# A change to a kernel

A Trainium2 kernel in raw Bass. Each change is traced through the code before it is run; then its result is given, and at the end why.

## The inputs

From the reference program:

~~~python
kernel_name = 'mk_gnn_ffn_d1_gnn_r16_01e7d6'
~~~

The reference program's inputs, by name, type and shape:

~~~text
x: float32 [625, 512]
src: int32 [10625]
dst: int32 [10625]
L0_gnn_eps: float32 []
L0_gnn_W1: float32 [512, 1024]
L0_gnn_b1: float32 [1024]
L0_gnn_g1: float32 [1024]
L0_gnn_be1: float32 [1024]
L0_gnn_W2: float32 [1024, 512]
L0_gnn_b2: float32 [512]
L0_gnn_g2: float32 [512]
L0_gnn_be2: float32 [512]
L0_ffn_Wr: float32 [512, 64]
L0_ffn_sWg: float32 [2, 512, 512]
L0_ffn_sWu: float32 [2, 512, 512]
L0_ffn_sWd: float32 [2, 512, 512]
L0_ffn_Wg: float32 [64, 512, 512]
L0_ffn_Wu: float32 [64, 512, 512]
L0_ffn_Wd: float32 [64, 512, 512]
~~~

## The kernel

This version passes the check below. Parts that the changes do not touch are left out, as marked.

~~~python
import concourse.bass as bass
from concourse import mybir
from contextlib import ExitStack
f32 = mybir.dt.float32
f32r = mybir.dt.float32r
bf16 = mybir.dt.bfloat16
i16 = mybir.dt.int16
i32 = mybir.dt.int32
u32 = mybir.dt.uint32
ALU = mybir.AluOpType
ACT = mybir.ActivationFunctionType
AX = mybir.AxisListType
def gnn_moe_kernel(nc, x_in, src_in, dst_in, eps_in, W1, b1, g1, be1, W2, b2, g2, be2,
                   Wr, sWg, sWu, sWd, Wg, Wu, Wd, out):
    N, D = x_in.shape
    NE = src_in.shape[0]
    H = W1.shape[1]
    E = Wg.shape[0]
# ... lines 19 to 21 left out
    P = 125
    T = N // P
    C = NE // P
    assert N == T * P and NE == C * P and D == 512 and H == 2 * D and E == 64
    KD = D // 128
    KH = H // 128
# ... lines 28 to 37 left out
    NP = 2 * HALF
# ... lines 39 to 43 left out
    MAXOV = 64
# ... lines 45 to 63 left out
    with ctx:
# ... lines 65 to 95 left out
        ident = m("ident", [128, 128], f32)
# ... lines 97 to 99 left out
        before = m("before", [P, P], bf16)
# ... lines 101 to 103 left out
        pidx = m("pidx", [128, 1], f32)
# ... lines 105 to 118 left out
        negm = m("negm", [P, T], f32)
        st6 = m("st6", [128, T, 6], f32)
        mv = m("mv", [128, T, 2], f32)
        veps = m("veps", [128, T], f32)
        vroot = m("vroot", [128, T], f32)
        rstd = m("rstd", [128, T], f32)
# ... lines 125 to 136 left out
        wr_f = m("wr_f", [128, KD, E], f32)
        cntL = m("cntL", [E, 128], f32)
        numL = m("numL", [E, 128], f32)
        iotaAB = m("iotaAB", [128, 2, 128], f32)
        x_sb = rX.place("x_sb", [P, T, D], f32)
        h0 = rH0.place("h0", [P, T, D], f32)
        rH0.rewind()
        xn = rH0.place("xn", [P, T, D], f32)
# ... lines 145 to 153 left out
        z2 = rAT.place("z2", [128, KD, NP], f32)
        lg = rAT.place("lg", [P, T, E + 2], f32)
# ... lines 156 to 158 left out
        kcol = rAT.place("kcol", [E, 4], f32)
        st4 = rAT.place("st4", [P, T, KD, 6], f32)
# ... lines 161 to 169 left out
        hT = rHT.place("hT", [128, KD, NP], f32)
        rHT.rewind()
        xnT = rHT.place("xnT", [128, KD, N], f32)
# ... lines 173 to 202 left out
        sw = [rOh.place(f"sw{i}", [128, KD, 512], f32) for i in range(3)]
# ... lines 204 to 213 left out
        gate = rRt.place("gate", [P, T, E], f32)
# ... lines 215 to 218 left out
        gates = rRt.place("gates", [128, E, 2], f32)
        cntb = rRt.place("cntb", [128, E], f32)
        rOh.at += 0
# ... lines 222 to 228 stand in the diff
        x_tab = nc.dram_tensor("x_tab", [N, D], f32, kind="Internal").ap()
        def sem(name):
            return ctx.enter_context(nc.semaphore(name))
        s_edges, s_x, s_vec, s_eps, s_wr = (sem(n) for n in
                                            ("edges_in", "x_in", "vectors_in", "eps_in", "router_in"))
        s_w1 = [sem(f"w1_in{i}") for i in range(2)]
        s_w2 = [sem(f"w2_in{i}") for i in range(2)]
        s_sw = [sem(f"shared_in{i}") for i in range(3)]
        s_ring = [sem(f"ring_in{i}") for i in range(NR)]
        s_pre = sem("prefilled")
        s_cst = sem("constants")
        s_v = sem("vector_step")
        s_a = sem("scalar_step")
        s_edgef, s_touch, s_rank, s_code, s_sel, s_col, s_round = (sem(n) for n in (
            "edges_float", "groups_touched", "chunk_ranks", "edge_codes", "chunk_choice", "chosen_columns", "rounds"))
        s_vecT, s_sm, s_vis, s_atc, s_h0, s_hi, s_lo, s_nrm, s_xs = (sem(n) for n in (
            "vectors_T", "group_onehots", "group_visited", "aT_copied", "h0_ready", "h0_rounded", "h0_rest", "norm_ready",
            "extra_round"))
        s_agg, s_hrow, s_hrT, s_hT = (sem(n) for n in ("aggregated", "h_rows", "h_rows_T", "hT_ready"))
        s_xagg, s_xrow, s_xT, s_hadd = (sem(n) for n in ("extra_aggregated", "extra_rows", "extra_rows_T", "hT_added"))
        s_colm, s_rep = sem("columns_ready"), sem("columns_spread")
# ... lines 250 to 256 stand in the diff
        s_oneh, s_prep, s_idx = sem("slot_onehot"), sem("slot_product"), sem("index_ready")
        s_ids, s_gts = sem("first_row_products"), sem("first_gates_ready")
        s_perm, s_moved, s_sorted = (sem(n) for n in ("order_matrix", "order_product", "sorted"))
        s_ovc, s_ovB, s_ov = sem("extra_cols"), sem("extra_spread"), sem("extra_ready")
        s_lv = sem("extra_step")
        s_acc, s_acc0 = sem("base_sum"), sem("first_sum")
        s_sg, s_su, s_sd = sem("shared_gate"), sem("shared_up"), sem("shared_down")
        s_ssilu, s_smul, s_sy = sem("shared_silu"), sem("shared_h"), sem("shared_added")
        s_g, s_u, s_th, s_d, s_tx = (sem(n) for n in ("gate_product", "up_product", "h_T", "down_product", "x_T"))
        s_silu, s_mul, s_hc, s_y = (sem(n) for n in ("silu_done", "h_done", "hT_copied", "y_ready"))
        s_xg = [sem(f"x_gathered{i}") for i in range(NX)]
        s_xc = sem("xT_copied")
        s_go = sem("indirect_let_through")
        s_scat = sem("y_added")
        s_base = sem("base_added")
# ... lines 272 to 286 left out
        def pieces(i):
            r, j = items[i]
            return PIECES if r < 2 and j >= PARTED else 1
        uses = [sum(pieces(i) for i in range(s, len(items), NR)) for s in range(NR)]
        def slot_of(r, j):
            return item_of[r, j] % NR
        def landed(r, j):
            i = item_of[r, j]
            return 16 * sum(pieces(a) for a in range(i % NR, i + 1, NR))
# ... lines 296 to 299 left out
        unit_at = {0: units[GAP]}
        late = units[GAP + 1:]
        free = [j for j in range(FIXED, FIXED + E - LAST - NBIG) if j not in (SPREAD + 4, SPREAD + 5)]
# ... lines 303 to 308 stand in the diff
            sp.dma_start(dst_i[:], dst_in.rearrange("(c p) -> c p", p=P)).then_inc(s_edges, 16)
            sp.dma_start(src_i[:], src_in.rearrange("(c p) -> c p", p=P)).then_inc(s_edges, 16)
            for a, b in PARTS:
                sp.dma_start(x_sb[a:b, :, :], x_in.rearrange("(t p) d -> p t d", p=P)[a:b, :, :]).then_inc(s_x, 16)
            for i in range(2):
                sp.dma_start(w1[i][:], w1_of[i]).then_inc(s_w1[i], 16)
            for i in range(2):
                sp.dma_start(w2[i][:], w2_of[i]).then_inc(s_w2[i], 16)
            for r in range(3):
                sp.dma_start(sw[r][:], shared[r][0]).then_inc(s_sw[r], 16)
            done = (s_g, s_u, s_d)
            number = {j: j for j in range(FIXED)}
            for i, (r, j) in enumerate(items):
                if i == 4:
                    sp.wait_ge(s_hT, T)
                if i == 8:
                    sp.wait_ge(s_z, KH)
                if i == 10:
# ... lines 327 to 336 stand in the diff
                    r0, j0 = items[i - NR]
                    sp.wait_ge(done[r0], j0 + 1)
                if j not in number:
                    if j == FIXED:
                        sp.wait_ge(s_sorted, 1)
                    number[j] = sp.value_load(order[0:1, RANK[j]:RANK[j] + 1], min_val=0, max_val=E - 1)
                if r == 2 and CAPS[j] == BIG:
                    sp.dma_start(ring[i % NR][:].rearrange("p (h b) n -> p h b n", h=2),
                                 down_pairs[number[j]]).then_inc(s_ring[i % NR], 16)
                else:
                    n = KD // pieces(i)
                    for k in range(0, KD, n):
                        sp.dma_start(ring[i % NR][:, k:k + n, :],
                                     experts[r][number[j]][:, k:k + n, :]).then_inc(s_ring[i % NR], 16)
            sp.wait_ge(s_ov, 1)
            total = sp.value_load(ovrow[0:1, 2 * MAXOV:2 * MAXOV + 1], min_val=0, max_val=MAXOV)
            with sp.If(total > 0):
                with sp.Fori(0, total) as o:
                    e = sp.value_load(ovrow[0:1, bass.ds(o + MAXOV, 1)], min_val=0, max_val=E - 1)
                    sp.wait_ge(s_d, o + E)
                    for r in range(2):
                        sp.dma_start(ring[r][:], experts[r][e]).then_inc(s_ring[r], 16)
                    sp.dma_start(ring[2][:].rearrange("p (h b) n -> p h b n", h=2), down_pairs[e]).then_inc(s_ring[2], 16)
            sp.wait_ge(s_base, 32)
            sp.wait_ge(s_scat, 16 * E)
        @block.gpsimd
        def _(pool):
            g = nc.gpsimd
            imp = dict(allow_small_or_imprecise_dtypes=True)
            g.iota(grp_lo[:], pattern=[[G, NG]], base=0, channel_multiplier=0, **imp).then_inc(s_cst, 1)
            g.iota(grp_hi[:], pattern=[[G, NG]], base=G, channel_multiplier=0, **imp).then_inc(s_cst, 1)
            g.memset(before[:], 1.0).then_inc(s_cst, 1)
            pool.wait_ge(s_cst, 3)
            g.affine_select(out=before[:], in_=before[:], compare_op=ALU.is_gt, fill=0.0, base=0,
                            pattern=[[1, P]], channel_multiplier=-1).then_inc(s_cst, 1)
            g.memset(ones_b[:], 1.0).then_inc(s_cst, 1)
            g.iota(iota_u[:], pattern=[[1, U]], base=-int(FAR), channel_multiplier=0, **imp).then_inc(s_cst, 1)
            g.iota(grp_of[:], pattern=[[G, NG], [0, U]], base=0, channel_multiplier=0, **imp).then_inc(s_cst, 1)
            g.iota(iota_s[:], pattern=[[1, P]], base=-P, channel_multiplier=0).then_inc(s_cst, 1)
            g.iota(iota_m[:], pattern=[[0, U], [1000, T], [1, G]], base=1000, channel_multiplier=0).then_inc(s_cst, 1)
            g.iota(steps[:], pattern=[[U, XROUNDS]], base=U, channel_multiplier=0, **imp).then_inc(s_cst, 1)
            g.memset(ident[:], 0.0).then_inc(s_cst, 1)
            pool.wait_ge(s_cst, 11)
            g.affine_select(out=ident[:], in_=ident[:], compare_op=ALU.not_equal, fill=1.0, base=0,
                            pattern=[[-1, 128]], channel_multiplier=1).then_inc(s_cst, 1)
            g.iota(pidx[:], pattern=[[0, 1]], base=0, channel_multiplier=1, **imp).then_inc(s_cst, 1)
            g.memset(zrows[:], 0.0).then_inc(s_cst, 1)
            pool.wait_ge(s_cst, 14)
            full = N // 128
            rest = full * 128 + EVEN
            g.dma_start(out[0:full * 128, :].rearrange("(t p) d -> p t d", p=128),
                        zrows[:].unsqueeze(1).broadcast_to([128, full, D])).then_inc(s_pre, 16)
            g.dma_start(out[full * 128:rest, :], zrows[0:EVEN, :]).then_inc(s_pre, 16)
            g.dma_start(out[rest:N, :], zrows[0:N - rest, :]).then_inc(s_pre, 16)
            g.memset(ones_f[:], 1.0).then_inc(s_cst, 1)
            g.iota(iotaAB[:, 0, :], pattern=[[0, 2], [1, BIG]], base=-int(FAR), channel_multiplier=0,
                   **imp).then_inc(s_cst, 1)
            g.iota(iotaAB[:, 1, :], pattern=[[0, 4], [1, SMALL]], base=BIG - int(FAR), channel_multiplier=0,
                   **imp).then_inc(s_cst, 1)
            g.iota(ntok[:], pattern=[[P, T]], base=-2 * int(FAR), channel_multiplier=1, **imp).then_inc(s_cst, 1)
            g.iota(gid[:, :, :, 0], pattern=[[128, T], [0, E]], base=0, channel_multiplier=0, **imp).then_inc(s_cst, 1)
            g.iota(gid[:, :, :, 1], pattern=[[P - 128, T], [0, E]], base=0, channel_multiplier=1, **imp).then_inc(s_cst, 1)
# ... lines 399 to 439 left out
            total = pool.value_load(ovrow[0:1, 2 * MAXOV:2 * MAXOV + 1], min_val=0, max_val=MAXOV)
# ... lines 441 to 453 left out
        def _(act):
            sc = nc.scalar
            at = 0
            for v, k in ((b1, KH), (g1, KH), (be1, KH), (b2, KD), (g2, KD), (be2, KD)):
# ... lines 458 to 464 stand in the diff
                              ACT.Copy).then_inc(s_atc, 1)
                sc.activation(out_t[:, 4, :, :], ps[0:P, q + 1, 0:P].rearrange("p (t d) -> p t d", t=T),
                              ACT.Copy).then_inc(s_atc, 1)
# ... lines 468 to 472 left out
            def hT_copy(b):
                act.wait_ge(s_hrT, b + 1)
                sc.activation(hT[:, :, b * P:(b + 1) * P],
                              ps[:, 6 + b % 2, 0:KD * P].rearrange("p (k n) -> p k n", k=KD), ACT.Copy).then_inc(s_hT, 1)
            def spread(b):
                for g in range(b * GB, (b + 1) * GB):
                    if g >= NREP:
                        act.wait_ge(s_sm, g - NREP + 1)
                    sc.activation(rep[g % NREP][:], col_m[:, g * U:(g + 1) * U].unsqueeze(2).broadcast_to([P, U, P]),
                                  ACT.Copy).then_inc(s_rep, 1)
# ... lines 483 to 487 left out
            sc.activation(vroot[0:P, :], veps[0:P, :], ACT.Sqrt).then_inc(s_root, 1)
            act.wait_ge(s_nrm, 1)
            for t in range(T):
                sc.activation(h0_hi[:, t, :], x_sb[:, t, :], ACT.Identity, bias=negm[:, t:t + 1],
                              scale=rstd[0:P, t:t + 1]).then_inc(s_hi, 1)
                sc.activation(h0[:, t, :], x_sb[:, t, :], ACT.Identity, bias=negm[:, t:t + 1],
                              scale=rstd[0:P, t:t + 1]).then_inc(s_h0, 1)
# ... lines 495 to 516 left out
            def z_copy(i, dst, bias):
                act.wait_ge(s_z, i + 1)
                q = 2 * (i % 2)
                sc.activation(dst.rearrange("p (h n) -> p h n", h=2), ps[:, q:q + 2, 0:HALF], ACT.Identity,
                              bias=vcols[:, bias:bias + 1]).then_inc(s_zc, 1)
            act.wait_ge(s_vecT, 2)
            act.wait_ge(s_agg, T)
            z_copy(0, zb[:, 0, :], 0)
            for f in range(KH):
                act.wait_ge(s_var, 2 + f)
                sc.activation(vroot[:, 0:1], veps[:, 0:1], ACT.Sqrt).then_inc(s_root, 1)
                if f + 1 < KH:
                    if f >= 1:
                        act.wait_ge(s_r, f)
                    z_copy(f + 1, zb[:, (f + 1) % 2, :], f + 1)
# ... lines 532 to 569 stand in the diff
                              ACT.Silu).then_inc(s_ssilu, 1)
            def unit(e, n):
                if n < NGU:
                    shared_silu(e * NGU + n)
                if e + 1 < NS:
                    if n == NGU - 1:
                        act.dma_start(sw[0][:], shared[0][e + 1]).then_inc(s_sw[0], 16)
                    if n == NGU:
                        act.wait_ge(s_su, NGU * (e + 1))
                        act.dma_start(sw[1][:], shared[1][e + 1]).then_inc(s_sw[1], 16)
                    if n == NPIECE - 1:
                        act.wait_ge(s_sd, T * (e + 1))
                        act.dma_start(sw[2][:], shared[2][e + 1]).then_inc(s_sw[2], 16)
            def x_copy(j, h, rows):
# ... lines 584 to 586 left out
                sc.activation(xT[h][:, :, 0:rows], ps[:, 4, 0:KD * rows].rearrange("p (k n) -> p k n", k=KD),
                              ACT.Copy).then_inc(s_xc, 1)
            def silu(j, h, wide):
# ... lines 590 to 595 left out
                sc.activation(o, i, ACT.Silu).then_inc(s_silu, 1)
            def h_copy(j, wide):
                act.wait_ge(s_th, j + 1)
                sc.activation(hTj[:, 0:wide], ps[:, 2, 0:wide], ACT.Copy).then_inc(s_hc, 1)
# ... lines 600 to 634 left out
        def _(dve):
            v = nc.vector
            n_v = [0]
            def link(ins):
                n_v[0] += 1
                ins.then_inc(s_v, 1)
# ... lines 641 to 648 left out
            dve.wait_ge(s_cst, 2)
            link(v.tensor_scalar(touchf[:], grp_hi[:], cmin[:], None, ALU.is_gt))
            v.scalar_tensor_tensor(touch[:], grp_lo[:], cmax[:], touchf[:], ALU.is_le, ALU.mult).then_inc(s_touch, 1)
# ... lines 652 to 654 left out
            v.scalar_tensor_tensor(src_s[:], src_t[:], -float(P), srcf[:], ALU.mult, ALU.add).then_inc(s_code, 1)
            v.scalar_tensor_tensor(code_m[:], src_t[:], 1000.0, dstf[:], ALU.mult, ALU.add).then_inc(s_code, 1)
# ... lines 657 to 660 left out
            dve.wait_ge(s_cst, 7)
# ... lines 662 to 666 left out
            def group_onehots(g, slot, spread):
# ... lines 668 to 672 left out
                else:
                    last = v.tensor_tensor(one_m[slot][:], iota_m[:], col_m[:, c].unsqueeze(2).broadcast_to([P, U, P]),
# ... lines 675 to 685 left out
            dve.wait_ge(s_cst, 9)
            def newton(n, m_):
                link(v.reciprocal(rstd[0:m_, 0:n], vroot[0:m_, 0:n]))
                link(v.tensor_tensor(vtmp[0:m_, 0:n], rstd[0:m_, 0:n], rstd[0:m_, 0:n], ALU.mult))
# ... lines 690 to 696 stand in the diff
                link(v.memset(marks[:, T:T + 1], 0.0))
                for t in range(T):
                    v.bn_aggr(mv[0:P, t, :], st6[0:P, t, :] if pieces is None else
                              pieces[:, t, :, :].rearrange("p d s -> p (d s)"))
                link(v.memset(marks[:, T:T + 1], 0.0))
# ... lines 702 to 714 stand in the diff
            link(v.tensor_reduce(most[:, 0:1], ps[0:1, 6, 64:64 + NG], axis=AX.X, op=ALU.max))
            link(v.tensor_scalar(more[:], steps[:], most[:, 0:1], None, ALU.is_lt))
            link(v.tensor_reduce(most[:, 1:2], more[:], axis=AX.X, op=ALU.add))
# ... lines 718 to 724 stand in the diff
            def h_rows(b):
                dve.wait_ge(s_agg, b + 1)
                if b >= 2:
                    dve.wait_ge(s_hrT, b - 1)
                v.scalar_tensor_tensor(hrow[b % 2][:], h0[:, b, :], eps1[:], ps[0:P, 4 + b % 2, :], ALU.mult,
                                       ALU.add).then_inc(s_hrow, 1)
# ... lines 731 to 746 left out
            v.memset(hT[:, :, (T - 1) * P:NP], 0.0).then_inc(s_hadd, 1)
# ... lines 748 to 750 left out
            with dve.If(more_rounds > 0):
                with dve.Fori(0, more_rounds) as o:
# ... lines 753 to 758 left out
                    for b in range(T):
# ... lines 760 to 767 left out
                        block = hT[:, :, b * P:(b + 1) * P]
                        v.tensor_tensor(block, block, ps[:, 7, 0:KD * P].rearrange("p (k n) -> p k n", k=KD),
                                        ALU.add).then_inc(s_hadd, 1)
            dve.wait_ge(s_hadd, 1)
            dve.wait_ge(s_hrT, T)
            block = hT[:, :, (T - 1) * P:N]
# ... lines 774 to 779 stand in the diff
                link(v.bn_stats(st6[:, 1, :], z[:, HALF:N]))
                link(v.bn_aggr(mv[:, 0, :], st6[:, 0:2, :].rearrange("p a b -> p (a b)")))
                v.tensor_scalar(veps[:, 0:1], mv[:, 0, 1:2], EPS, None, ALU.add).then_inc(s_var, 1)
            def bn_scale(i, gam, bet):
                dve.wait_ge(s_root, i + 2)
                newton(1, 128)
                link(v.tensor_tensor(bscale[:, i:i + 1], rstd[:, 0:1], vcols[:, gam:gam + 1], ALU.mult))
                link(v.tensor_tensor(vtmp[:, 0:1], mv[:, 0, 0:1], bscale[:, i:i + 1], ALU.mult))
                v.tensor_tensor(bshift[:, i:i + 1], vcols[:, bet:bet + 1], vtmp[:, 0:1], ALU.subtract).then_inc(s_sc, 1)
            bn_stats_of(zb[:, 0, :], 0)
            for f in range(KH):
                bn_scale(f, KH + f, 2 * KH + f)
# ... lines 792 to 827 stand in the diff
                            ALU.subtract).then_inc(s_shift, 1)
            link(v.memset(top8[:, :, TOPK:8], NEG))
            for t in range(T):
                ins = v.match_replace(lmark[:, t, :], top8[:, t, :], lg[:, t, :], -NEG)
            link(ins)
            v.tensor_scalar(maskb[:], lmark[:, :, 0:E], 1.0e38, None, ALU.is_gt).then_inc(s_mask, 1)
            dve.wait_ge(s_mask, 1)
            link(v.tensor_scalar(unm[:], lmark[:, :, 0:E], 1.0e38, None, ALU.is_le))
            dve.wait_ge(s_cst, 20)
            left = lg[:, :, 0:E]
            def gates_of_all():
                dve.wait_ge(s_exp, 1)
                link(v.tensor_tensor(gate[:], gate[:], maskb[:], ALU.mult))
                link(v.tensor_reduce(rsum[:, 0, :], gate[:], axis=AX.X, op=ALU.add))
                link(v.reciprocal(rsum[:, 1, :], rsum[:, 0, :]))
                link(v.tensor_tensor(gate[:], gate[:], rsum[:, 1, :].unsqueeze(2).broadcast_to([P, T, E]), ALU.mult))
                link(v.tensor_copy(gid[:, :, :, 2], gate[:]))
                link(v.tensor_tensor(left, gate[:], gid[:, :, :, 2], ALU.subtract))
# ... lines 846 to 864 left out
            def slot_onehot(e):
# ... lines 866 to 870 left out
                v.tensor_tensor(onehot[e % 2][:].rearrange("p t a c -> p t (a c)")[:, :, 0:n],
                                iotaAB[0:P, :, :].rearrange("p a c -> p (a c)")[:, 0:n].unsqueeze(1).broadcast_to([P, T, n]),
                                slotv[:, :, at[e]].broadcast_to([P, T, n]), ALU.is_equal).then_inc(s_oneh, 1)
            def sort_keys():
                link(v.tensor_scalar(key[:], cntb[0:E, :], float(E), None, ALU.mult))
                link(v.memset(key[:, 0:FIXED], 1.0e6))
                link(v.scalar_tensor_tensor(key[:], iotaAB[0:E, 0, 0:E], -1.0, key[:], ALU.mult, ALU.add))
                link(v.tensor_tensor(keyd[:], key[:], ident[0:E, 0:E], ALU.mult))
                link(v.tensor_reduce(kcol[:, 0:1], keyd[:], axis=AX.X, op=ALU.add))
                link(v.tensor_scalar(keyd[:], key[:], kcol[:, 0:1], None, ALU.is_gt))
                link(v.tensor_reduce(kcol[:, 1:2], keyd[:], axis=AX.X, op=ALU.add))
                link(v.tensor_scalar(kcol[:, 1:2], kcol[:, 1:2], -FAR, None, ALU.add))
# ... lines 883 to 890 stand in the diff
                v.tensor_copy(orderB[:], ps[:, 6, E:2 * E])
                v.tensor_copy(cntS[:], ps[:, 6, 0:E]).then_inc(s_sorted, 1)
            rows = ps[:, 7, 0:16].rearrange("p (a c) -> p a c", a=2)
# ... lines 894 to 927 left out
            def extra_columns():
# ... lines 929 to 937 left out
                for r in range(3):
                    v.tensor_scalar(diag[:, r, :], ident[0:MAXOV, 0:MAXOV], ocol[:, r:r + 1], None,
                                    ALU.mult).then_inc(s_ovc, 1)
            def extra_rows():
# ... lines 942 to 945 left out
                v.tensor_copy(ovrow[:, 2 * MAXOV:2 * MAXOV + 1], incl[0:1, E - 1:E]).then_inc(s_ov, 1)
            def mult(j, h, ga, gb, wide):
# ... lines 948 to 952 left out
                last = v.scalar_tensor_tensor(o, o, ga, u, ALU.mult, ALU.mult)
                if wide > AW:
                    last = v.scalar_tensor_tensor(hs[h][:, AW:wide], hs[h][:, AW:wide], gb, ps[:, 1, AW:wide],
                                                  ALU.mult, ALU.mult)
                last.then_inc(s_mul, 1)
            def unit(e, n):
                if n < NGU:
# ... lines 960 to 964 left out
                    v.tensor_tensor(part, part, ps[:, 6, 0:PART[h]], ALU.mult).then_inc(s_smul, 1)
                else:
                    t = n - NGU
# ... lines 968 to 974 stand in the diff
            slot_onehot(0)
            first_indices(0)
            slot_onehot(1)
# ... lines 978 to 980 left out
            unit(*units[1])
            slot_onehot(2)
            first_gates(0)
# ... lines 984 to 989 stand in the diff
            sort_keys()
# ... lines 991 to 998 stand in the diff
                if j + AHEAD + 2 < E:
                    slot_onehot(j + AHEAD + 2)
                mult(j, j % 2, gates[:, j, 0:1], gates[:, j, 1:2], WIDE[j])
# ... lines 1002 to 1015 left out
            total = dve.value_load(ovrow[0:1, 2 * MAXOV:2 * MAXOV + 1], min_val=0, max_val=MAXOV)
            with dve.If(total > 0):
                with dve.Fori(0, total) as o:
# ... lines 1019 to 1027 left out
                    v.tensor_tensor(onehot[0][:, :, 0, :], iotaAB[0:P, 0:1, :].broadcast_to([P, T, 128]),
                                    lsv[:].unsqueeze(2).broadcast_to([P, T, 128]), ALU.is_equal).then_inc(s_oneh, 1)
# ... lines 1030 to 1036 left out
        def _(pe):
            t_ = nc.tensor
            pe.wait_ge(s_touch, 1)
            pe.wait_ge(s_cst, 5)
            t_.matmul(ps[0:C, 6, 0:NG], before[0:C, 0:C], touch[:], start=True, stop=True)
            t_.matmul(ps[:, 6, 64:64 + NG], ones_b[0:C, :], touch[:], start=True, stop=True).then_inc(s_rank, 1)
# ... lines 1043 to 1058 left out
            def aggregate(from_aT, bank, done):
# ... lines 1060 to 1063 left out
                last.then_inc(done, 1)
            def block_aggregate(b):
# ... lines 1066 to 1068 left out
                if b >= 2:
                    pe.wait_ge(s_hrow, b - 1)
                aggregate(aT[b % 2], 4 + b % 2, s_agg)
            def row_transposes(rows, bank, done):
                for k in range(KD):
                    last = t_.transpose(ps[:, bank, k * P:(k + 1) * P], rows[:, k * 128:(k + 1) * 128], ident[0:P, 0:P])
                last.then_inc(done, 1)
            def block_transposes(b):
                pe.wait_ge(s_hrow, b + 1)
# ... lines 1078 to 1086 left out
            pe.wait_ge(s_cst, 12)
            t_.transpose(ps[:, 7, 0:NVEC], vrows[:], ident[0:NVEC, 0:NVEC]).then_inc(s_vecT, 1)
            t_.matmul(ps[0:P, 7, 300:301], ones_row[:], eps_sb[:], start=True, stop=True).then_inc(s_vecT, 1)
# ... lines 1090 to 1101 left out
            with pe.If(more_rounds > 0):
                with pe.Fori(0, more_rounds) as o:
# ... lines 1104 to 1106 left out
                    for b in range(T):
# ... lines 1108 to 1112 left out
                        pe.wait_ge(s_hrow, T - 1)
                        pe.wait_ge(s_hadd, o * T + (b + 1))
                        aggregate(aT[1], 5, s_xagg)
                        pe.wait_ge(s_xrow, o * T + (b + 1))
                        row_transposes(hrow[1], 7, s_xT)
                pe.wait_ge(s_hadd, more_rounds * T + 1)
# ... lines 1119 to 1124 stand in the diff
                if f % 4 == 0:
                    pe.wait_ge(s_w1[buf], 16)
                if f >= 2:
                    pe.wait_ge(s_zc, f - 1)
                q = 2 * (f % 2)
                col = (f % 4) * 128
                for k in range(KD):
                    for h in range(2):
                        last = t_.matmul(ps[:, q + h, 0:HALF], w1[buf][:, k, col:col + 128], halves(hT, k)[h],
                                         start=(k == 0), stop=(k == KD - 1))
                last.then_inc(s_z, 1)
            def z2_product(d, ks):
                q = 2 * (d % 2)
                col = d * 128
                for k in ks:
                    if d == 0:
                        if k % KD == 0:
                            pe.wait_ge(s_w2[k // KD], 16)
                        pe.wait_ge(s_r, k + 1)
                    for h in range(2):
                        last = t_.matmul(ps[:, q + h, 0:HALF], w2[k // KD][:, k % KD, col:col + 128], halves(r1, k)[h],
                                         start=(k == 0), stop=(k == KH - 1))
# ... lines 1147 to 1158 stand in the diff
            z2_product(0, range(0, KH - 2))
            pe.wait_ge(s_zc, KH)
# ... lines 1161 to 1201 stand in the diff
                for t in range(T):
                    for s in range(t + 1):
                        t_.matmul(ps[0:P, 7, t * E:(t + 1) * E], before[:] if s == t else ones_b[:, 0:P],
                                  maskb[:, s, :], start=(s == 0), stop=(s == t))
                for s in range(T):
                    last = t_.matmul(ps[:, 7, T * E:(T + 1) * E], ones_b[:], maskb[:, s, :], start=(s == 0),
                                     stop=(s == T - 1))
                last.then_inc(s_pos, 1)
            def slot_product(e):
# ... lines 1211 to 1214 left out
                for a in range(2 if CAPS[e] > BIG else 1):
                    for t in range(T):
                        last = t_.matmul(ps[:, 7, 8 * a:8 * a + 5], onehot[e % 2][:, t, a, :],
# ... lines 1218 to 1220 left out
            def first_product(e, lo, hi, done):
                for a in range(2):
                    for t in range(T):
                        last = t_.matmul(ps[:, 7, 8 * a + lo:8 * a + hi], onehot[e][:, t, a, :], gid[:, t, e, lo:hi],
                                         start=(t == 0), stop=(t == T - 1))
                last.then_inc(done, 1)
# ... lines 1227 to 1235 left out
                else:
                    pe.wait_ge(s_gts, e)
                first_product(e, 2, 5, s_prep)
# ... lines 1239 to 1245 stand in the diff
                if n < NGU:
                    i = e * NGU + n
                    f, h = n // 2, n % 2
# ... lines 1249 to 1252 left out
                else:
                    shared_down(e, n - NGU)
            def shared_gate(e, n, i, f, h, c0):
# ... lines 1256 to 1266 stand in the diff
                last.then_inc(s_sg, 1)
            def shared_up(e, n, i, f, h, c0):
                if n == 0:
                    pe.wait_ge(s_sw[1], 16 * (e + 1))
                if i >= 1:
                    pe.wait_ge(s_smul, i)
                for k in range(KD):
                    last = t_.matmul(ps[:, 6, 0:PART[h]], sw[1][:, k, f * 128:(f + 1) * 128],
                                     xnT[:, k, c0:c0 + PART[h]], start=(k == 0), stop=(k == KD - 1))
                last.then_inc(s_su, 1)
            def shared_down(e, t):
                if t == 0:
                    pe.wait_ge(s_sw[2], 16 * (e + 1))
# ... lines 1280 to 1306 left out
            def tiled(bank, big, small, w, done):
                if small is not None:
                    small_tiles(bank, small, w)
                big_tiles(bank, big, w).then_inc(done, 1)
# ... lines 1311 to 1340 left out
            def order_products():
                pe.wait_ge(s_perm, 3)
                pe.wait_ge(s_smul, GAP + 1)
                for i, lhs in enumerate((cntL, numL)):
                    last = t_.matmul(ps[:, 6, i * E:(i + 1) * E], lhs[:], perm[:], start=True, stop=True)
                last.then_inc(s_moved, 1)
            def weights(r, j):
# ... lines 1348 to 1353 stand in the diff
            unit(*units[1], parts=(0,))
            first_rows(1)
            unit(*units[1], parts=(1,))
# ... lines 1357 to 1435 left out
~~~

## The check

Each version is built for the chip and then run in the instruction-level simulator with its race detector on. The run must end, and the outputs must be finite and agree with the reference within bounds. A version can fail by a data race, a semaphore race, a deadlock, NaN or inf, wrong values, a read of memory that it has not written, or a refusal by the build. The simulator fills memory that was never written with NaN and refuses most reads of bytes that still belong to an earlier tile.

## Change 1, to the kernel above

~~~diff
--- before.py
+++ after.py
@@ -222,7 +222,7 @@
         scratch = rOh.place("scratch", [128, 3, E], f32)
         extra, incl, cmp64 = (scratch[:, i, :] for i in range(3))
         over = incl
-        ones_f = m("ones_f", [MAXOV, 128], f32)
+        ones_f = m("ones_f", [128, 128], f32)
         diag = rMisc.place("diag", [MAXOV, 3, MAXOV], f32)
         offb = rMisc.place("offb", [128, MAXOV], f32)
         ps = ctx.enter_context(nc.psum_tensor("ps", [128, 8, 512], f32))
@@ -250,7 +250,8 @@
         s_var, s_root = sem("variance"), sem("root")
         s_z, s_zc, s_sc, s_r = (sem(n) for n in ("z_product", "z_copied", "bn_scale", "relu_done"))
         s_h2T, s_x1 = sem("h2_T"), sem("x1_piece")
-        s_xn, s_xnp, s_xnT = sem("xn_tile"), sem("xn_T"), sem("xnT_ready")
+        s_xn, s_xna, s_xnp, s_xnT = sem("xn_tile"), sem("xn_tile_scalar"), sem("xn_T"), sem("xnT_ready")
+        s_wsum, s_wc, s_x1p, s_x1c = sem("router_sums"), sem("router_centred"), sem("x1_T"), sem("x1T_copied")
         s_xtab, s_lg, s_lgc = sem("x_tab_out"), sem("logits"), sem("logits_copied")
         s_shift, s_exp, s_mask, s_pos, s_route = (sem(n) for n in (
             "logits_less_max", "exps", "mask", "positions", "routed"))
@@ -303,6 +304,12 @@
         unit_at.update({free[i * len(free) // len(late)]: u for i, u in enumerate(late)})
         AFTER = min(j for j in unit_at if j > SPREAD + 5)
         assert max(unit_at) < BASE_AFTER
+        DT = 2
+        def xn_ready(engine, t):
+            if t < DT:
+                engine.wait_ge(s_xn, t + 1)
+            else:
+                engine.wait_ge(s_xna, t - DT + 1)
         block = ctx.enter_context(nc.Block())
         @block.sync
         def _(sp):
@@ -327,10 +334,10 @@
                     sp.wait_ge(s_z, KH + KD)
                 if i == 12:
                     for t in range(T):
-                        sp.wait_ge(s_xn, t + 1)
+                        xn_ready(sp, t)
                         for a, b in PARTS:
                             sp.dma_start(x_tab[t * P + a:t * P + b, :], xn[a:b, t, :]).then_inc(s_xtab, 16)
-                    sp.wait_ge(s_acc, 1)
+                    sp.wait_ge(s_acc, T)
                     sp.wait_ge(s_xnp, T)
                     sp.wait_ge(s_xtab, 32 * T)
                 if i >= NR:
@@ -458,7 +465,7 @@
                 act.dma_start(vrows[at:at + k, :], v.rearrange("(k p) -> k p", p=128)).then_inc(s_vec, 16)
                 at += k
             act.dma_start(eps_sb[:], eps_in).then_inc(s_eps, 16)
-            act.dma_start(wr_f[:], Wr.rearrange("(p k) e -> p k e", p=128)).then_inc(s_wr, 16)
+            act.dma_start(wr_f[:], Wr.rearrange("(k p) e -> p k e", p=128)).then_inc(s_wr, 16)
             def at_copy(b, into, q):
                 out_t = aT[into].rearrange("p t (g d) -> p g t d", g=GB)
                 sc.activation(out_t[:, 0:4, :, :], ps[0:P, q, 0:4 * P].rearrange("p (g t d) -> p g t d", g=4, t=T),
@@ -532,38 +539,60 @@
                 act.wait_ge(s_sc, f + 1)
                 sc.activation(r1[:, f, :], zb[:, f % 2, :], ACT.Relu, bias=bshift[:, f:f + 1],
                               scale=bscale[:, f:f + 1]).then_inc(s_r, 1)
+            def x1_copy(d):
+                q = 2 * (d % 2)
+                act.wait_ge(s_x1p, d + 1)
+                sc.activation(xnT[:, d, 0:4 * P], ps[:, q, 0:4 * P], ACT.Copy)
+                sc.activation(xnT[:, d, 4 * P:N], ps[:, q + 1, 0:P], ACT.Copy).then_inc(s_x1c, 1)
             act.wait_ge(s_sc, KH)
             z_copy(KH, z2[:, 0, :], 3 * KH)
             for d in range(KD):
                 i = KH + d
                 act.wait_ge(s_var, 2 + i)
                 sc.activation(vroot[:, 0:1], veps[:, 0:1], ACT.Sqrt).then_inc(s_root, 1)
-                if d + 1 < KD:
-                    z_copy(i + 1, z2[:, d + 1, :], 3 * KH + d + 1)
+                if d == 0:
+                    z_copy(i + 1, z2[:, 1, :], 3 * KH + 1)
+                if d == KD - 1:
+                    x1_copy(2)
                 act.wait_ge(s_sc, i + 1)
                 sc.activation(z2[:, d, :], z2[:, d, :], ACT.Relu, bias=bshift[:, i:i + 1],
                               scale=bscale[:, i:i + 1]).then_inc(s_r, 1)
+                if 1 <= d < KD - 1:
+                    z_copy(i + 1, z2[:, d + 1, :], 3 * KH + d + 1)
+                if d == KD - 2:
+                    x1_copy(0)
+                    x1_copy(1)
+            x1_copy(KD - 1)
             act.wait_ge(s_var, 2 + KH + KD)
             sc.activation(vroot[0:P, :], veps[0:P, :], ACT.Sqrt).then_inc(s_root, 1)
+            act.wait_ge(s_lg, 1)
+            sc.activation(lg[:, :, 0:E], ps[0:P, 7, 128:128 + T * E].rearrange("p (t e) -> p t e", t=T),
+                          ACT.Copy).then_inc(s_lgc, 1)
+            def xn_tile(t):
+                sc.activation(xn[:, t, :].rearrange("p (k c) -> p k c", k=KD),
+                              x_sb[:, t, :].rearrange("p (c k) -> p k c", k=KD), ACT.Identity, bias=negm[:, t:t + 1],
+                              scale=rstd[0:P, t:t + 1]).then_inc(s_xna, 1)
             def xn_copy(t):
                 act.wait_ge(s_xnp, t + 1)
                 sc.activation(xnT[:, :, t * P:(t + 1) * P],
                               ps[:, t % 2, 0:KD * P].rearrange("p (k n) -> p k n", k=KD), ACT.Copy).then_inc(s_xnT, 1)
-            def lg_copy(t):
-                act.wait_ge(s_lg, t + 1)
-                sc.activation(lg[:, t, 0:E], ps[0:P, 2 + t, 0:E], ACT.Copy).then_inc(s_lgc, 1)
-            xn_copy(0)
-            for t in range(1, T):
+            act.wait_ge(s_nrm, 2)
+            xn_tile(DT)
+            for t in range(DT + 1):
                 xn_copy(t)
-                lg_copy(t - 1)
-            lg_copy(T - 1)
+            for t in range(DT + 1, T):
+                xn_tile(t)
             act.wait_ge(s_shift, 1)
-            sc.activation(gate[:], gate[:], ACT.Exp).then_inc(s_exp, 1)
+            for t in range(T):
+                last = sc.activation(gate[:, t, :], gate[:, t, :], ACT.Exp, scale=rstd[0:P, t:t + 1])
+            last.then_inc(s_exp, 1)
+            for t in range(DT + 1, T):
+                xn_copy(t)
             def shared_silu(i):
                 e, f, h = i // NGU, i % NGU // 2, i % 2
                 act.wait_ge(s_sg, i + 1)
                 if i == 0:
-                    act.wait_ge(s_acc, 1)
+                    act.wait_ge(s_x1, KD)
                 if i == NGU:
                     act.wait_ge(s_sd, T)
                 sc.activation(hsT[:, f, h * HALF:h * HALF + PART[h]], ps[:, 5, 0:PART[h]],
@@ -690,7 +719,7 @@
                 link(v.tensor_tensor(vtmp[0:m_, 0:n], vtmp[0:m_, 0:n], veps[0:m_, 0:n], ALU.mult))
                 link(v.tensor_scalar(vtmp[0:m_, 0:n], vtmp[0:m_, 0:n], -0.5, 1.5, ALU.mult, ALU.add))
                 link(v.tensor_tensor(rstd[0:m_, 0:n], rstd[0:m_, 0:n], vtmp[0:m_, 0:n], ALU.mult))
-            def layernorm(dst, src, roots, done, pieces=None, split=False):
+            def layernorm(dst, src, roots, done, pieces=None):
                 if pieces is None:
                     for t in range(T):
                         v.bn_stats(st6[0:P, t, :], src[:, t, :])
@@ -702,13 +731,12 @@
                 v.tensor_scalar(veps[0:P, :], mv[0:P, :, 1], EPS, None, ALU.add).then_inc(s_var, 1)
                 dve.wait_ge(s_root, roots)
                 newton(T, P)
+                v.scalar_tensor_tensor(negm[:], mv[0:P, :, 0], -1.0, rstd[0:P, :], ALU.mult, ALU.mult).then_inc(s_nrm, 1)
                 if done is None:
                     return
-                for t in range(T):
-                    o, i = dst[:, t, :], src[:, t, :]
-                    if split:
-                        o, i = o.rearrange("p (k c) -> p k c", k=KD), i.rearrange("p (c k) -> p k c", k=KD)
-                    v.tensor_scalar(o, i, mv[0:P, t, 0:1], rstd[0:P, t:t + 1],
+                for t in range(DT):
+                    v.tensor_scalar(dst[:, t, :].rearrange("p (k c) -> p k c", k=KD),
+                                    src[:, t, :].rearrange("p (c k) -> p k c", k=KD), mv[0:P, t, 0:1], rstd[0:P, t:t + 1],
                                     ALU.subtract, ALU.mult).then_inc(done, 1)
             block_onehots(0)
             dve.wait_ge(s_cst, 10)
@@ -718,7 +746,6 @@
             v.tensor_copy(rounds_i[:], most[:, 1:2]).then_inc(s_round, 1)
             dve.wait_ge(s_x, 32)
             layernorm(None, x_sb, 1, None)
-            v.scalar_tensor_tensor(negm[:], mv[0:P, :, 0], -1.0, rstd[0:P, :], ALU.mult, ALU.mult).then_inc(s_nrm, 1)
             dve.wait_ge(s_vecT, 2)
             v.tensor_copy(vcols[:], ps[:, 7, 0:3 * (KH + KD)])
             link(v.tensor_scalar(eps1[:], ps[0:P, 7, 300:301], 1.0, None, ALU.add))
@@ -774,6 +801,9 @@
             v.tensor_tensor(block, block, ps[:, 6 + (T - 1) % 2, 0:KD * P].rearrange("p (k n) -> p k n", k=KD),
                             ALU.add).then_inc(s_hT, 1)
             v.tensor_tensor(x_sb[:], x_sb[:], h0[:], ALU.add).then_inc(s_acc0, 1)
+            dve.wait_ge(s_wsum, 1)
+            v.scalar_tensor_tensor(wr_f[:], ps[:, 5, 0:E].unsqueeze(1).broadcast_to([128, KD, E]), -1.0 / D, wr_f[:],
+                                   ALU.mult, ALU.add).then_inc(s_wc, 1)
             def bn_stats_of(z, i):
                 dve.wait_ge(s_zc, i + 1)
                 v.bn_stats(st6[:, 0, :], z[:, 0:HALF])
@@ -792,36 +822,34 @@
                 if f + 1 < KH:
                     bn_stats_of(zb[:, (f + 1) % 2, :], f + 1)
             def x1_piece(d):
-                q = 4 + 2 * (d % 2)
                 dve.wait_ge(s_h2T, d + 1)
                 if d == 0:
                     dve.wait_ge(s_acc0, 1)
                 v.tensor_tensor(x_sb[:, 0:4, d * 128:(d + 1) * 128], x_sb[:, 0:4, d * 128:(d + 1) * 128],
-                                ps[0:P, q, :].rearrange("p (t n) -> p t n", t=4), ALU.add)
+                                ps[0:P, 4 + d % 2, :].rearrange("p (t n) -> p t n", t=4), ALU.add)
                 v.tensor_tensor(x_sb[:, 4, d * 128:(d + 1) * 128], x_sb[:, 4, d * 128:(d + 1) * 128],
-                                ps[0:P, q + 1, 0:128], ALU.add).then_inc(s_x1, 1)
+                                ps[0:P, 6, d % 2 * 128:(d % 2 + 1) * 128], ALU.add).then_inc(s_x1, 1)
                 dve.wait_ge(s_x1, d + 1)
                 for t in range(T):
                     v.bn_stats(st4[:, t, d, :], x_sb[:, t, d * 128:(d + 1) * 128])
-            bn_stats_of(z2[:, 0, :], KH)
+            NEG = -3.0e38
+            v.memset(lg[:, :, E:E + 2], NEG)
             for d in range(KD):
+                bn_stats_of(z2[:, d, :], KH + d)
                 bn_scale(KH + d, 3 * KH + KD + d, 3 * KH + 2 * KD + d)
-                if d + 1 < KD:
-                    bn_stats_of(z2[:, d + 1, :], KH + d + 1)
                 if d >= 1:
                     x1_piece(d - 1)
+                if d == KD - 2:
+                    x1_piece(d)
             x1_piece(KD - 1)
             dve.wait_ge(s_x1, KD)
-            layernorm(xn, x_sb, 2 + KH + KD, s_xn, st4, split=True)
-            dve.wait_ge(s_xn, T)
+            layernorm(xn, x_sb, 2 + KH + KD, s_xn, st4)
+            def add_normed(t):
+                xn_ready(dve, t)
+                xs = x_sb[:, t, :].rearrange("p (c k) -> p k c", k=KD)
+                v.tensor_tensor(xs, xs, xn[:, t, :].rearrange("p (k c) -> p k c", k=KD), ALU.add).then_inc(s_acc, 1)
+            dve.wait_ge(s_lgc, 1)
             for t in range(T):
-                xs = x_sb[:, t, :].rearrange("p (c k) -> p k c", k=KD)
-                ins = v.tensor_tensor(xs, xs, xn[:, t, :].rearrange("p (k c) -> p k c", k=KD), ALU.add)
-            ins.then_inc(s_acc, 1)
-            NEG = -3.0e38
-            v.memset(lg[:, :, E:E + 2], NEG)
-            for t in range(T):
-                dve.wait_ge(s_lgc, t + 1)
                 ins = v.max(top8[:, t, :], lg[:, t, 0:E])
             link(ins)
             v.tensor_tensor(gate[:], lg[:, :, 0:E], top8[:, :, 0:1].broadcast_to([P, T, E]),
@@ -883,8 +911,8 @@
                 v.tensor_scalar(perm[:], iotaAB[0:E, 0, 0:E], kcol[:, 1:2], None, ALU.is_equal).then_inc(s_perm, 1)
                 link(v.tensor_tensor(keyd[:], cntb[0:E, :], ident[0:E, 0:E], ALU.mult))
                 link(v.tensor_reduce(kcol[:, 2:3], keyd[:], axis=AX.X, op=ALU.add))
-                v.tensor_scalar(cntL[:], ones_f[:], kcol[:, 2:3], None, ALU.mult).then_inc(s_perm, 1)
-                v.tensor_scalar(numL[:], ones_f[:], pidx[0:E, :], None, ALU.mult).then_inc(s_perm, 1)
+                v.tensor_scalar(cntL[:], ones_f[0:E, :], kcol[:, 2:3], None, ALU.mult).then_inc(s_perm, 1)
+                v.tensor_scalar(numL[:], ones_f[0:E, :], pidx[0:E, :], None, ALU.mult).then_inc(s_perm, 1)
             def take_sorted():
                 dve.wait_ge(s_moved, 1)
                 v.tensor_copy(order[:], ps[0:1, 6, E:2 * E])
@@ -968,7 +996,7 @@
                     i = e * T + t
                     dve.wait_ge(s_sd, i + 1)
                     if i == 0:
-                        dve.wait_ge(s_acc, 1)
+                        dve.wait_ge(s_acc, T)
                     if i >= T:
                         dve.wait_ge(s_sy, i - T + 1)
                     v.tensor_tensor(x_sb[:, t, :], x_sb[:, t, :], ps[0:P, 5, :], ALU.add).then_inc(s_sy, 1)
@@ -984,6 +1012,8 @@
             first_gates(1)
             indices(2)
             slot_onehot(3)
+            add_normed(0)
+            add_normed(1)
             mult(0, 0, gates[:, 0, 0:1], gates[:, 0, 1:2], WIDE[0])
             slot_onehot(4)
             fill_slots(FIXED, E)
@@ -991,8 +1021,11 @@
             indices(AHEAD)
             slot_onehot(AHEAD + 2)
             unit(*unit_at[0])
+            add_normed(2)
+            add_normed(3)
             take_sorted()
             load_order(FIXED)
+            add_normed(4)
             for j in range(1, E):
                 if j + AHEAD < E:
                     indices(j + AHEAD)
@@ -1119,6 +1152,12 @@
             block_transposes(T - 1)
             def halves(t, k):
                 return [t[:, k, 0:HALF], t[:, k, HALF:NP]]
+            pe.wait_ge(s_wr, 16)
+            pe.wait_ge(s_cst, 15)
+            pe.wait_ge(s_hrow, T)
+            for k in range(KD):
+                last = t_.matmul(ps[:, 5, 0:E], ones_f[:], wr_f[:, k, :], start=(k == 0), stop=(k == KD - 1))
+            last.then_inc(s_wsum, 1)
             pe.wait_ge(s_hT, T)
             for f in range(KH):
                 buf = f // 4
@@ -1147,12 +1186,12 @@
                 if ks[-1] == KH - 1:
                     last.then_inc(s_z, 1)
             def h2_transpose(d):
-                q = 4 + 2 * (d % 2)
                 pe.wait_ge(s_r, KH + d + 1)
                 if d >= 2:
                     pe.wait_ge(s_x1, d - 1)
                 for t in range(T):
-                    last = t_.transpose(ps[0:P, q + t // 4, (t % 4) * 128:(t % 4 + 1) * 128],
+                    bank, col = (4 + d % 2, t) if t < 4 else (6, d % 2)
+                    last = t_.transpose(ps[0:P, bank, col * 128:(col + 1) * 128],
                                         z2[:, d, t * P:(t + 1) * P], ident[:])
                 last.then_inc(s_h2T, 1)
             pe.wait_ge(s_zc, KH - 1)
@@ -1161,41 +1200,61 @@
             z2_product(1, range(0, KH - 2))
             z2_product(0, range(KH - 2, KH))
             z2_product(1, range(KH - 2, KH))
-            for d in range(2, KD):
-                pe.wait_ge(s_zc, KH + d - 1)
-                z2_product(d, range(KH))
-                h2_transpose(d - 2)
+            pe.wait_ge(s_zc, KH + 1)
+            z2_product(2, range(0, 5))
+            h2_transpose(0)
+            z2_product(2, range(5, KH))
+            h2_transpose(1)
+            pe.wait_ge(s_zc, KH + 2)
+            z2_product(3, range(0, 6))
+            h2_transpose(2)
+            z2_product(3, range(6, KH))
+            pe.wait_ge(s_sw[0], 16)
             def keep_warm(n):
                 for _ in range(n):
-                    t_.matmul(ps[:, 0, :], ident[:], hT[:, 0, 0:512], start=True, stop=True)
-            pe.wait_ge(s_zc, KH + KD - 1)
+                    t_.matmul(ps[:, 4, :], ident[:], sw[0][:, 0, :], start=True, stop=True)
+            def x1_transpose(d):
+                q = 2 * (d % 2)
+                pe.wait_ge(s_x1, d + 1)
+                pe.wait_ge(s_zc, KH + 3 + d % 2)
+                if d >= 2:
+                    pe.wait_ge(s_x1c, d - 1)
+                for t in range(T):
+                    last = t_.transpose(ps[:, q + t // 4, t % 4 * P:(t % 4 + 1) * P], x_sb[:, t, d * 128:(d + 1) * 128],
+                                        ident[0:P, 0:P])
+                last.then_inc(s_x1p, 1)
+            def logits(d):
+                pe.wait_ge(s_x1c, d + 1)
+                if d == 0:
+                    pe.wait_ge(s_wc, 1)
+                for t in range(T):
+                    last = t_.matmul(ps[0:P, 7, 128 + t * E:128 + (t + 1) * E], xnT[:, d, t * P:(t + 1) * P],
+                                     wr_f[:, d, :], start=(d == 0 and t == 0), stop=(d == KD - 1 and t == T - 1))
+                if d == KD - 1:
+                    last.then_inc(s_lg, 1)
+            x1_transpose(0)
+            x1_transpose(1)
+            logits(0)
+            x1_transpose(2)
+            logits(1)
+            logits(2)
             keep_warm(2)
-            h2_transpose(KD - 2)
-            keep_warm(3)
             h2_transpose(KD - 1)
-            keep_warm(5)
-            pe.wait_ge(s_zc, KH + KD)
+            keep_warm(2)
+            x1_transpose(3)
+            keep_warm(1)
+            logits(3)
+            keep_warm(4)
             def xn_transpose(t):
-                pe.wait_ge(s_xn, t + 1)
+                xn_ready(pe, t)
                 if t >= 2:
                     pe.wait_ge(s_xnT, t - 1)
                 for k in range(KD):
                     last = t_.transpose(ps[:, t % 2, k * P:(k + 1) * P], xn[:, t, k * 128:(k + 1) * 128],
                                         ident[0:P, 0:P])
                 last.then_inc(s_xnp, 1)
-            def logits(t):
-                pe.wait_ge(s_xnT, t + 1)
-                for k in range(KD):
-                    last = t_.matmul(ps[0:P, 2 + t, 0:E], xnT[:, k, t * P:(t + 1) * P], wr_f[:, k, :],
-                                     start=(k == 0), stop=(k == KD - 1))
-                last.then_inc(s_lg, 1)
-            xn_transpose(0)
-            pe.wait_ge(s_wr, 16)
-            pe.wait_ge(s_x1, KD)
-            for t in range(1, T):
+            for t in range(DT + 1):
                 xn_transpose(t)
-                logits(t - 1)
-            logits(T - 1)
             def positions():
                 pe.wait_ge(s_cst, 20)
                 pe.wait_ge(s_mask, 1)
@@ -1239,7 +1298,7 @@
             def extra_spread():
                 pe.wait_ge(s_ovc, 3)
                 for r in range(3):
-                    last = t_.matmul(ps[:, 6, r * MAXOV:(r + 1) * MAXOV], ones_f[:], diag[:, r, :],
+                    last = t_.matmul(ps[:, 6, r * MAXOV:(r + 1) * MAXOV], ones_f[0:MAXOV, :], diag[:, r, :],
                                      start=True, stop=True)
                 last.then_inc(s_ovB, 1)
             def unit(e, n, parts=(0, 1)):
@@ -1256,11 +1315,13 @@
                 if n == 0:
                     pe.wait_ge(s_sw[0], 16 * (e + 1))
                 if i == 0:
-                    pe.wait_ge(s_lgc, T)
+                    pe.wait_ge(s_xnT, DT + 1)
                 elif n == 0:
                     pe.wait_ge(s_sy, T * e)
                 else:
                     pe.wait_ge(s_ssilu, i)
+                if i == 1:
+                    pe.wait_ge(s_xnT, T)
                 for k in range(KD):
                     last = t_.matmul(ps[:, 5, 0:PART[h]], sw[0][:, k, f * 128:(f + 1) * 128],
                                      xnT[:, k, c0:c0 + PART[h]], start=(k == 0), stop=(k == KD - 1))
@@ -1348,6 +1409,8 @@
                 pe.wait_ge(s_ring[slot_of(r, j)], landed(r, j))
                 return ring[slot_of(r, j)]
             unit(*units[0], parts=(0,))
+            for t in range(DT + 1, T):
+                xn_transpose(t)
             positions()
             unit(*units[0], parts=(1,))
             first_rows(0)
~~~

### Trace

1. Hunks in order.
- `ones_f` goes from [64,128] to [128,128], with the same 512 bytes per partition.
- New semaphores: `s_xna`, `s_wsum`, `s_wc`, `s_x1p`, `s_x1c`. New helper `xn_ready`, with DT=2.
- SP at i==12 uses `xn_ready` and `s_acc` T.
- `wr_f` loads as "(k p) e".
- ACT: `x1_copy`, a moved `z_copy`, one logits copy from bank 7, `xn_tile`, Exp scaled by `rstd`, and a new wait in `shared_silu`.
- DVE: `negm` moves inside `layernorm`, `wr_f` is centred from bank 5, `x1_piece` reads banks 4/5 and 6, the lg memset is earlier, and `add_normed` is deferred.
- DVE slices of `ones_f`; unit waits on `s_acc` T.
- PE: column sums in bank 5, h2 transposes in 4/5/6, x1 transposes in 0-3, logits in bank 7 at 128:448, warmers in bank 4, xn transposes split 0-2 and 3-4, and new `s_xnT` waits.

2. Is the algebra right? The sum over all k and partitions of `wr_f`, times -1/D, added to `wr_f`, gives W minus its column mean. Then x1·(W-mean) equals (x1-mean)·W. `rstd` is positive, so top-k on unscaled logits is unchanged, and Exp with `scale=rstd[0:P, t:t + 1]` restores the softmax exponent. `x1_transpose(d)` puts feature d*128+p on partition p, and the new load puts the same feature at `wr_f[p, d]`. The permuted xn layout no longer meets `wr_f`. The values agree.

3. Is `ones_f` ready at `pe.wait_ge(s_cst, 15)`? The pool waits for 14, then `g.memset(ones_f[:], 1.0)` is the fifteenth increment; the DMAs between use `s_pre`. The pool queue is FIFO, and mid-count waits such as 12 have the same form. K=128 and M=128 are legal. The other readers slice to 64 partitions.

4. Column sums in bank 5. Block 3 used it, and in extra rounds `aggregate(aT[1], 5, ...)` did. `pe.wait_ge(s_hrow, T)` follows all of those reads. DVE waits `s_wsum`, reads one PSUM input, and overwrites `wr_f` after PE has read it. `logits(0)` waits `s_wc`. The next bank-5 writer is `h2_transpose(1)`, gated by `s_r` KH+2, which descends from DVE work after the read.

5. Could the z2 phase deadlock?
- d=0: ACT does sqrt, z_copy(KH+1), relu 0. PE has product 1 issued beforehand.
- d=1: relu 1, then z_copy(KH+2). PE's product 2 waits zc KH+1, and `h2_transpose(0)` needs only relu 0. DVE does stats 1, scale 1, piece 0.
- d=2: DVE does stats 2 (zc KH+3), scale 2, piece 1, piece 2 (h2T 3). ACT does relu 2, z_copy(KH+3), x1_copy(0), x1_copy(1). PE has `h2_transpose(2)` behind relu 2 and part of product 3, then finishes product 3, then x1_transpose(0) needing s_x1 1.
- d=3: DVE stats 3 releases the sqrt; ACT x1_copy(2) needs x1p 3, which needs s_x1 3 and x1c 1, both available. Then scale 3, relu 3, `h2_transpose(3)`, piece 3, x1_transpose(3), x1_copy(3).

No cycle appears.

6. Banks 0-3. x1_transpose(0) waits zc KH+3, which is the read of product 2 in banks 0/1. x1_transpose(1) waits KH+4, for banks 2/3. d=2 and d=3 wait x1c 1 and 2. xn_transpose(0) and (1) reuse banks 0/1 after `logits(2)` waited x1c 3. These close.

7. Bank 4 warmers: the first follows `logits(2)`, which follows x1p 3 and so s_x1 3, when piece 2 has left bank 4. `sw[0]` is loaded, since `pe.wait_ge(s_sw[0], 16)` is new here.

8. Bank 6 carries both parities: `(6, d % 2)`. Is `h2_transpose(1)` (columns 128:256) ordered after piece 0's read of 0:128? PE waits s_r KH+2, and DVE issues piece 0 after the s_sc that feeds it. No semaphore orders them. The same holds for `h2_transpose(2)` against piece 1, since it waits s_x1 1 only. The bytes are disjoint; only the bank is shared. The Trainium skill's PSUM page says two engines in one bank and quadrant at once collide.

Timing after s_sc: DVE spends about 0.66 µs on the 512-column add and then about 0.26 µs in bank 6. PE needs the relu (about 0.9 µs) and then four transposes before t=4 reaches bank 6, near 1.5 µs or later. Actual overlap is unlikely. A bank-level happens-before check would object, while a byte-level or time-level one would not. This stays an open risk.

9. Logits accumulation: `start=(d == 0 and t == 0)` in bank 7. By the PSUM page, first_mm clears the bank's bits. Thus t=1..4 at d=0 overwrite and d=1..3 add. No other start hits bank 7 in between, and `positions` comes later, behind `s_mask`.

10. xnT reuse. x1_copy writes over hT, whose last readers were the z products; the warmers no longer read hT. xn_copy(0) overwrites x1T after ACT waited `s_lg` 1, so after all logits reads. The first shared gate reads tokens 0:PART[0], about 313, inside tiles 0-2 (375), and waits xnT 3. i==1 waits xnT 5, and the up product of unit 0 uses the same first half.

11. PE/ACT tail: PE transposes 0,1,2; ACT makes tile 2, copies 0-2, makes tiles 3 and 4, waits `s_shift`, does Exp, then copies 3 and 4. PE transposes 3 (xna 2, xnT 2) and 4 (xna 3, xnT 3) after unit 0's gate part. DVE gives `s_shift` from `s_lgc` alone. No cycle.

12. Deferred adds: tiles 0,1 wait s_xn, tiles 2-4 wait xna 1-3, so ACT has read `x_sb` first. Total increments are 5. SP waits 5 at i==12, while add 4 comes after `take_sorted`. That needs `s_moved`, behind s_perm 3 and s_smul GAP+1. Items 0-11 are issued before the wait, so the first experts can proceed. Unit GAP is an up/silu unit, as `s_smul, GAP + 1` shows, so DVE does not meet its own `s_acc` T wait early. The ring layout is left out.

13. `negm` is rewritten after ACT's h0 tiles, which precede the later sqrt that DVE awaits. xn overlays h0, whose last reader is `s_acc0`. The early lg memset sits beside z2 in rAT, placed after it with no rewind shown among the printed placements; lines 156-158 and 145-153 are left out. `shared_silu` waiting `s_x1` KD also sits behind `s_shift` in ACT order, hence after every DVE layernorm read.

14. Weighing: values, counts and cycles all close. The riskiest new access is bank 6 shared by alternate h2 transposes and DVE reads. Its columns are closed by `pe.wait_ge(s_x1, d - 1)`; its bank is not closed by any wait. The forecast is a pass, with a bank-granular race report as the main alternative.

Verdict before the run: it passes the check (chance of passing: 68 in 100).

### Result

The version failed with a data race.

~~~text
PsumBankConflict: PSUM bank conflict (core 0): DVE READ(ps) and the earlier PE WRITE(ps) both use PSUM bank 6, partitions 0-31, and nothing orders them: the earlier instruction is PE instruction #327 and engine DVE is only synchronized with PE instructions through #316.
Prior Instruction I-7030 :  PE Matmult out=[dt.float32@ps_set+3200:[[4096, 125], [1, 128]]] in=[dt.float32@ident_49_set:[[128, 128], [1, 128]], dt.float32@z2_106_set+1126:[[2504, 128], [1, 125]]] start_tensor_calc=True stop_tensor_calc=True is_transpose=True tile_size=(128, 128) tile_position=(0, 0)  update:S[h2_T]++1
Current Instruction I-4155 : DVE TensorTensor out=[dt.float32@x_sb_95_set+2048:[[2560, 125], [1, 128]]] in=[dt.float32@x_sb_95_set+2048:[[2560, 125], [1, 128]], dt.float32@ps_set+3072:[[4096, 125], [1, 128]]] op=AluOpType.add  update:S[x1_piece]++1
~~~

## Trying a fix

Step 8 found this fault. Offset 3200 is bank 6, column 128: PE's t=4 transpose of `h2_transpose(1)`. Offset 3072 is column 0, read by DVE in `x1_piece(0)`. The tuple `(6, d % 2)` separates columns, not banks. PE needs `s_x1` at d before each t=4 write.

~~~diff
--- before.py
+++ after.py
@@ -1191,4 +1191,6 @@
                     pe.wait_ge(s_x1, d - 1)
                 for t in range(T):
+                    if t == 4 and d >= 1:
+                        pe.wait_ge(s_x1, d)
                     bank, col = (4 + d % 2, t) if t < 4 else (6, d % 2)
                     last = t_.transpose(ps[0:P, bank, col * 128:(col + 1) * 128],
~~~

The bank 6 add of piece d-1 carries the d-th `s_x1` increment, so each t=4 write now follows the preceding read. Piece d-1 needs `s_h2T` at d, signalled by the earlier transposes, and its scale work needs products and copies already issued, so no cycle arises. Nothing changes in counts or space. The remaining risk is another bank conflict, or a fault in left-out lines, that this first report hid. Chance of passing: 80 in 100.

The patched version failed with a data race.

~~~text
RaceCondition: Single-core race (core 0)
WRITE(x_sb_95) without proper synchronization with prior op READ(x_sb_95) which is PE instruction #364, but this WRITE is only synchronized with PE instructions through #358.
Prior Instruction I-7082 :  PE Matmult wait:S[x1T_copied]>=1 out=[dt.float32@ps_set:[[4096, 128], [1, 125]]] in=[dt.float32@ident_49_set:[[128, 125], [1, 125]], dt.float32@x_sb_95_set+256:[[2560, 125], [1, 128]]] start_tensor_calc=True stop_tensor_calc=True is_transpose=True tile_size=(128, 128) tile_position=(0, 0) 
Current Instruction I-4227 : DVE TensorTensor wait:S[h2_T]>=3 out=[dt.float32@x_sb_95_set+256:[[2560, 125], [512, 4], [1, 128]]] in=[dt.float32@x_sb_95_set+256:[[2560, 125], [512, 4], [1, 128]], dt.float32@ps_set+2048:[[4096, 125], [1, 512]]] op=AluOpType.add 
~~~

### A second try, on top of the first

The bank 6 conflict is gone; the first cause held, and a second fault that it hid now shows. The message's DVE add waits `s_h2T` at 3 and writes `x_sb` from 256, the columns of `x1_piece(2)`. The PE read is `x1_transpose(2)`, waiting `s_x1c` at 1. That transpose already follows a third `s_x1`, so the add is a repeat. In the loop, d=2 runs piece 1 and, through the added `if d == KD - 2:`, piece 2, and d=3 runs piece 2 again through the kept `if d >= 1:`. The repeat adds the same columns twice and raises `s_x1` to 5, so counts stop naming pieces. The added line set it off; step 5 lists only piece 3 at d=3. Each piece must run once. Bounding the kept condition preserves the early piece 2 that PE's order wants.

~~~diff
--- before.py
+++ after.py
@@ -838,5 +838,5 @@
                 bn_stats_of(z2[:, d, :], KH + d)
                 bn_scale(KH + d, 3 * KH + KD + d, 3 * KH + 2 * KD + d)
-                if d >= 1:
+                if 1 <= d < KD - 1:
                     x1_piece(d - 1)
                 if d == KD - 2:
~~~

The loop now runs piece 0 at d=1, pieces 1 and 2 at d=2, and piece 3 follows it, giving exactly four `s_x1` increments. PE reads each column block after its only update, and the first patch's waits at 1, 2 and 3 still match their pieces. Stats 3 needs no further piece, so no deadlock is added. Overlays in left-out lines and the later tail remain the main risk. Chance of passing: 80 in 100.

The patched version passed the check.

The pass confirms both cures together; the second edit was never run alone, and the patched version was not run on a chip. Given up is any overlap of the t=4 transposes of `h2_transpose(1)` and `h2_transpose(2)` with the preceding piece's bank 6 read. The first forecast's "each t=4 write now follows the preceding read" failed at d=3 while piece 2 repeated: nothing ordered the repeat's bank 6 read against the t=4 write of `h2_transpose(3)`. The second try's "The bank 6 conflict is gone" therefore did not hold for that repeat. The second's "only update" is false: `add_normed` also writes `x_sb`.

## Why change 1 failed

The Trainium skill's PSUM page asks for a guard by bank × quadrant, not by address. Before the change, `q = 4 + 2 * (d % 2)` gave alternate iterations separate bank pairs, so waiting for piece d-2 sufficed. By that page, accesses that overlap on a chip raise `PSUM_COLLISION` and colliding reads mostly return wrong data.

The second rule: a counted wait names a piece only if its count matches the increments that the code makes. The waits on `s_x1` assume one increment per piece, which held before the change.

The trace in hindsight. Step 8 named the exact pair and stated that no semaphore orders it. It then leaned on estimated durations to call overlap unlikely, and step 14 forecast a pass. The PSUM page's rule to guard by bank × quadrant, together with `if d >= 2`, was enough to forecast the race. Timing gives no order.

Step 5 was also false. At d=3 it listed "scale 3, relu 3, `h2_transpose(3)`, piece 3", with no second piece 2. Listing the calls of the loop's last trip from the code would have found it, and the second run reported its write to `x_sb` as a race.

By the code, the extra increment, the fourth, can also release `x1_transpose(3)`, which waits for 4, before piece 3. The duplicate also undoes step 7, "piece 2 has left bank 4", because it reads bank 4 again with nothing ordering that read against the `keep_warm(2)` writes there. No run reported these two effects. The patched version has neither the duplicate nor the missing bank 6 wait.

Step 14's "values, counts and cycles all close" was therefore wrong for the values and the counts.

To carry over. When a change packs outputs of successive iterations into one PSUM bank, require that semaphore waits, directly or through a chain, order each PE write and each access by another engine to the same bank and quadrant, even at disjoint columns, and do not let estimated timing stand in for that order. When a pipelined loop gains a special-case call, list every call by index through the last trip.
